# A change to a kernel

A Trainium2 kernel in raw Bass. Each change is traced through the code before it is run; then its result is given, and at the end why.

## The inputs

From the reference program:

~~~python
kernel_name = 'mk_gnn_resnorm_d1_gnn_r8_62d724'
~~~

The reference program's inputs, by name, type and shape:

~~~text
x: float32 [8192, 256]
src: int32 [131072]
dst: int32 [131072]
edge_attr_64: float32 [131072, 64]
L0_gnn_w_e: float32 [64, 256]
L0_gnn_b_e: float32 [256]
L0_gnn_w1: float32 [256, 256]
L0_gnn_b1: float32 [256]
L0_gnn_w2: float32 [256, 256]
L0_gnn_b2: float32 [256]
L0_gnn_bn1_g: float32 [256]
L0_gnn_bn1_b: float32 [256]
L0_gnn_in_w: float32 [768, 256]
L0_gnn_in_b: float32 [768]
L0_gnn_out_w: float32 [256, 256]
L0_gnn_out_b: float32 [256]
L0_gnn_bn2_g: float32 [256]
L0_gnn_bn2_b: float32 [256]
L0_gnn_m_w1: float32 [256, 512]
L0_gnn_m_b1: float32 [512]
L0_gnn_m_w2: float32 [512, 256]
L0_gnn_m_b2: float32 [256]
L0_gnn_bn3_g: float32 [256]
L0_gnn_bn3_b: float32 [256]
~~~

## The kernel

This version passes the check below. Parts that the changes do not touch are left out, as marked.

~~~python
from contextlib import ExitStack
import concourse.bass as bass
from concourse import mybir
fp32 = mybir.dt.float32
f32r = mybir.dt.float32r
i32 = mybir.dt.int32
ALU = mybir.AluOpType
ACT = mybir.ActivationFunctionType
AX = mybir.AxisListType
N, C, E, ED = 8192, 256, 131072, 64
H, NPG = 4, 32
DH = C // H
CC = C // 128
P = 128
TG = 8
GE = TG * P
NG = E // GE
PG = TG // 2
NP = NG * PG
IT = 32
GI = NG // IT
TI = GI * PG // 2
ND = NP // 2
NB = N // IT
NX = 8
NM = 8
NEA = 3
AHEAD = 3
XB = 16
XB_ROWS = N // XB // P
XB_PAIR = XB * PG + 16
SLACK = 1
BN_SCALE = 1.0 / (1.0 + 1e-5) ** 0.5
LN_EPS = 1e-5
PER = N // NG
V_INB, V_B1, V_B2, V_G1, V_A1, V_OB, V_G2, V_A2, V_MB1, V_MB2, V_G3, V_A3 = (
    0, 6, 8, 10, 12, 14, 16, 18, 20, 24, 26, 28)
NV = 30
NODE_TURNS = 13
LAST_START = ND + 3
NODE_START = [TI * (j + 2) - 1 for j in range(IT - 1)] + [LAST_START]
TURNS = LAST_START + NODE_TURNS
EA_PE = XB_PAIR // PG + 1
def nodes_in(turn):
    return [(j, turn - at) for j, at in enumerate(NODE_START) if 0 <= turn - at < NODE_TURNS]
def heads_in(turn):
    return [(i, turn - TI * i + 1) for i in range(IT) if 0 <= turn - TI * i + 1 < 2 * TI]
class Kept:
    pass
def gnn_layer(nc, t, out):
    k = Kept()
    k.t, k.out = t, out
    k.sum_dram = nc.dram_tensor("sum_dram", (N, C), fp32, kind="Internal").ap()
    k.oT_dram = nc.dram_tensor("oT_dram", (IT, P, CC, NB), fp32, kind="Internal").ap()
    k.xb_dram = nc.dram_tensor("xb_dram", (N, C), fp32, kind="Internal").ap()
    with ExitStack() as ctx:
        def sb(name, shape, dt=fp32):
            return ctx.enter_context(nc.sbuf_tensor(name, shape, dt))
        k.bank = [ctx.enter_context(nc.psum_tensor(f"bank{n}", [P, 512], fp32)) for n in range(6)]
        k.EA, k.G = k.bank[0:4], k.bank[4]
        k.both = ctx.enter_context(nc.psum_tensor("both", [P, 1024], fp32))
        k.X = [k.both[:, 0:512], k.bank[5], k.both[:, 512:1024]]
        k.aggT = sb("aggT", [P, CC, N])
        k.ident, k.iota = sb("ident", [P, P]), sb("iota", [P, P])
        k.even, k.eps = sb("even", [P, 1]), sb("eps", [P, 1])
        k.vecT = sb("vecT", [P, NV])
        k.s12 = sb("s12", [P, 8])
        k.c0, k.c3, k.mb1 = sb("c0", [P, CC]), sb("c3", [P, CC]), sb("mb1", [P, 4])
        k.fold = sb("fold", [P, CC])
        k.base_i, k.bad_i = sb("base_i", [P, P], i32), sb("bad_i", [P, 1], i32)
        k.lohi = sb("lohi", [P, 6])
        k.srcs = sb("srcs", [P, NG * TG], i32)
        k.rel = sb("rel", [P, NG, TG])
        k.we = sb("we", [P, C])
        k.be_rows, k.be_hl = sb("be_rows", [P, C]), sb("be_hl", [P, C], f32r)
        k.be_ones = sb("be_ones", [P, P], f32r)
        k.xrow = sb("xrow", [P, 2, XB_ROWS, C])
        k.iwT, k.owT = sb("iwT", [P, CC, 3 * C]), sb("owT", [P, CC, C])
        k.w1, k.w2 = sb("w1", [P, CC, C]), sb("w2", [P, CC, C])
        k.m1, k.m2 = sb("m1", [P, CC, 2 * C]), sb("m2", [P, 4, C])
        k.xg = sb("xg", [P, NX, 2 * C])
        k.ea = sb("ea", [P, NEA, 4 * P])
        k.mh, k.ml = sb("mh", [P, NM, 2 * C], f32r), sb("ml", [P, NM, 2 * C], f32r)
        k.onehot = sb("onehot", [P, 2, TG, P], f32r)
        k.agg = sb("agg", [P, C])
        k.xT = sb("xT", [P, 3, CC, NB])
        k.qT, k.kT = sb("qT", [P, CC, NB]), sb("kT", [P, CC, NB])
        k.vn = sb("vn", [P, 2, C])
        k.dif, k.probT = sb("dif", [P, 2 * H, NPG]), sb("probT", [P, 2 * H, P])
        k.ex = k.prob = k.dif
        k.mx, k.sm, k.rs = sb("mx", [P, 2 * H]), sb("sm", [P, 2 * H]), sb("rs", [P, 2 * H])
        k.oT = sb("oT", [P, 2, CC, NB])
        k.h1, k.o, k.z = sb("h1", [P, CC, NB]), sb("o", [P, CC, NB]), sb("z", [P, CC, NB])
        k.h2 = sb("h2", [P, 4, NB])
        k.xn, k.y = sb("xn", [P, 2, 2, C]), sb("y", [P, 1, 2, C])
        k.dst_g = k.h2[:, :, :].rearrange("p c n -> p (c n)").bitcast(i32)
        k.dst_p = k.oT[:, :, :, :].rearrange("p a c (g t) -> p (a c g) t", t=TG).bitcast(i32)
        k.gammas = k.xn[:, :, :, :].rearrange("p a b c -> p (a b) c")[:, 0:3, :]
        k.r = k.y[:, 0, :, :]
        k.stats, k.mv = sb("stats", [P, 2, 6]), sb("mv", [P, 2, 2])
        k.logv, k.root = sb("logv", [P, 2]), sb("root", [P, 2])
        k.rstd, k.fix = sb("rstd", [P, 2]), sb("fix", [P, 2])
        program(nc, k)
def program(nc, k):
    t, EA, G, X = k.t, k.EA, k.G, k.X
    aggT, ident, vecT, s12 = k.aggT, k.ident, k.vecT, k.s12
    xg, ea, mh, ml, onehot = k.xg, k.ea, k.mh, k.ml, k.onehot
    with ExitStack() as ctx:
        def sem(name):
            return ctx.enter_context(nc.semaphore(name))
# ... lines 111 to 122 left out
        s_bias, s_spread = sem("s_biases_made"), sem("s_base_copied")
# ... lines 124 to 129 left out
            "s_group_summed", "s_agg_copied", "s_agg_transposed", "s_agg_added"))
        s_oh = sem("s_onehot_made")
        s_pre = [sem(f"s_agg_preloaded_{n}") for n in range(2)]
        s_xT = [sem(f"s_xT_loaded_{n}") for n in range(3)]
        s_qc, s_v, s_vc = sem("s_q_k_copied"), sem("s_v"), sem("s_v_copied")
        s_sc, s_dif, s_exp, s_prob, s_soft = (sem(n) for n in (
            "s_scores", "s_scores_shifted", "s_exp", "s_probs", "s_softmax_chain"))
        s_av, s_oc = sem("s_attention_out"), sem("s_attention_out_copied")
        s_ost = [sem(f"s_oT_stored_{n}") for n in range(2)]
        s_p1, s_h1, s_p2, s_o, s_z = (sem(n) for n in ("s_w1_product", "s_h1", "s_w2_product",
                                                       "s_out_made", "s_z"))
        s_p3, s_h2, s_p4 = sem("s_m1_product"), sem("s_h2"), sem("s_m2_product")
        s_xn = [sem(f"s_x_rows_{n}") for n in range(2)]
        s_r, s_st, s_mv, s_log, s_root, s_rs, s_y = (sem(n) for n in (
            "s_row", "s_stats", "s_variance", "s_log_variance", "s_root", "s_rstd_chain", "s_y"))
        s_out = [sem(f"s_out_stored_{n}") for n in range(2)]
# ... lines 146 to 149 left out
        out_blocks = k.out.rearrange("(i b p) c -> i p b c", b=2, p=P)
        @block.sync
        def _(sp):
            def load_ea(n):
                if n >= NEA:
                    sp.wait_ge(s_prod, 2 * (n - NEA) + 2)
                sp.dma_start(ea[:, n % NEA, :], t["ea"][n, :, :]).then_inc(s_ea[n % NEA], 16)
            def load_xT(i):
                if i >= 3:
                    sp.wait_ge(s_o, i - 2)
                    sp.wait_ge(s_v, i - 2)
                sp.dma_start(k.xT[:, i % 3, :, :], t["xT"][i, :, :, :]).then_inc(s_xT[i % 3], 16)
            def preload(i):
                if i >= 2:
                    sp.wait_ge(s_pre[i % 2], 16 * (i // 2))
                sp.dma_start(aggT[:, :, i * NB:(i + 1) * NB],
                             t["xT"][i, :, :, :]).then_inc(s_pre[i % 2], 16)
# ... lines 167 to 177 left out
            def load_part(m):
                if m >= 2:
                    sp.wait_ge(s_xbst[m % 2], 16 * (m // 2))
                sp.dma_start(k.xrow[:, m % 2, :, :], x_parts[m, :, :, :]).then_inc(s_xrow[m % 2], 16)
            for m in range(2):
                load_part(m)
            for turn in range(TURNS):
# ... lines 185 to 193 left out
                    load_part(m + 1)
                if p == 3 and i + AHEAD < IT:
                    preload(i + AHEAD)
                if p == 5 and i + 1 < IT:
                    load_xT(i + 1)
                for h, step in heads_in(turn):
                    if step == 11:
                        sp.wait_ge(s_oc, h + 1)
                        sp.dma_start(k.oT_dram[h, :, :, :], k.oT[:, h % 2, :, :]
                                     ).then_inc(s_ost[h % 2], 16)
                for j, step in nodes_in(turn):
                    if step == 4:
                        if j == 0:
                            sp.wait_ge(s_scaled, 1)
                        if j >= 2:
                            sp.wait_ge(s_r, j - 1)
                        sp.dma_start(k.xn[:, j % 2, :, :], x_blocks[j, :, :, :]
                                     ).then_inc(s_xn[j % 2], 16)
                    if step == 12:
                        sp.wait_ge(s_y, j + 1)
                        sp.dma_start(out_blocks[j, :, :, :], k.y[:, 0, :, :]
                                     ).then_inc(s_out[j % 2], 16)
            def stored():
                for n in range(2):
                    sp.wait_ge(s_out[n], 16 * (IT // 2))
                    sp.wait_ge(s_ost[n], 16 * (IT // 2))
            with sp.If(sp.value_load(k.bad_i[0:1, 0:1], min_val=0, max_val=1) > 0):
                stored()
                sp.sem_inc(s_go, 1)
# ... lines 223 to 256 left out
        def _(act):
# ... lines 258 to 287 left out
            def attention(i, step):
                if step == 4:
                    if i == 0:
                        act.wait_ge(s_vec, 16)
                    biased(k.kT, X[0], vecT[:, V_INB + 2:V_INB + 4], ACT.Identity)
                    biased(k.qT, X[2], vecT[:, V_INB:V_INB + 2], ACT.Identity).then_inc(s_qc, 1)
                if step == 6:
                    act.wait_ge(s_dif, i + 1)
                    nc.scalar.activation(k.ex[:, :, :], k.dif[:, :, :], ACT.Exp,
                                         scale=DH ** -0.5).then_inc(s_exp, 1)
                if step == 9:
                    if i == IT - 1:
                        act.wait_ge(s_v, i + 1)
                    nc.scalar.copy(k.vn[:, :, :].rearrange("p b c -> p (b c)"), X[0][:, :]
                                   ).then_inc(s_vc, 1)
                if step == 11:
                    if i == IT - 1:
                        act.wait_ge(s_av, i + 1)
                    if i >= 2:
                        act.wait_ge(s_ost[i % 2], 16 * (i // 2))
                    nc.scalar.copy(k.oT[:, i % 2, :, :].rearrange("p c n -> p (c n)"), X[1][:, :]
                                   ).then_inc(s_oc, 1)
            def node(j, step):
                A, B, L, M, D = (X[1], X[1], X[1], X[2], X[2]) if j < IT - 1 else (
                    EA[0], EA[1], EA[2], EA[0], EA[1])
                if step == 1:
                    if j >= IT - 2:
                        act.wait_ge(s_p1, j + 1)
                    biased(k.h1, A, vecT[:, V_B1:V_B1 + 2], ACT.Relu).then_inc(s_h1, 1)
                if step == 5:
                    act.wait_ge(s_o, j + 1)
                    if j == 0:
                        act.wait_ge(s_bias, 1)
                    if j >= IT - 2:
                        act.wait_ge(s_p4, j)
                    for c in range(CC):
                        ins = nc.scalar.activation(k.z[:, c, :], k.o[:, c, :], ACT.Identity,
                                                   bias=k.c3[:, c:c + 1], scale=s12[:, 4 + c:5 + c])
                    ins.then_inc(s_z, 1)
                if step in (7, 8):
                    half = step - 7
                    if j >= IT - 3:
                        act.wait_ge(s_p3, 2 * j + half + 1)
                    biased(k.h2[:, 2 * half:2 * half + 2, :], (L, M)[half],
                           k.mb1[:, 2 * half:2 * half + 2], ACT.Relu).then_inc(s_h2, 1)
                if step == 11:
                    act.wait_ge(s_mv, j + 1)
                    if j >= IT - 3:
                        act.wait_ge(s_rs, 3 * j)
                    nc.scalar.activation(k.logv[:, :], k.mv[:, :, 1], ACT.Ln, bias=k.eps[:, 0:1]
                                         ).then_inc(s_log, 1)
                    act.wait_ge(s_log, j + 1)
                    nc.scalar.activation(k.root[:, :], k.logv[:, :], ACT.Exp, scale=-0.5
                                         ).then_inc(s_root, 1)
# ... lines 342 to 364 left out
        def _(dve):
            made = [0]
            def step_of(ins):
                ins.then_inc(s_own, 1)
                made[0] += 1
            def settle():
                dve.wait_ge(s_own, made[0])
# ... lines 372 to 412 left out
            settle()
            nc.vector.tensor_copy(k.bad_i[:, :], span).then_inc(s_spread, 1)
            def weights(turn):
                if turn == 1:
                    dve.wait_ge(s_gam, 16)
                    dve.wait_ge(s_ow, 16)
                    dve.wait_ge(s_w2, 16)
                    dve.wait_ge(s_m2, 16)
                    for n, (w, blocks) in enumerate(((k.w2, CC), (k.owT, CC), (k.m2, 4))):
                        ins = nc.vector.scalar_tensor_tensor(
                            w[:, :, :], w[:, :, :], BN_SCALE,
                            k.gammas[:, n:n + 1, :].to_broadcast([P, blocks, C]),
                            ALU.mult, ALU.mult)
                    ins.then_inc(s_scaled, 1)
                    dve.wait_ge(s_vec, 16)
                    for n, v in enumerate((V_G1, V_G2, V_G3)):
                        ins = nc.vector.tensor_scalar(s12[:, 2 * n:2 * n + 2], vecT[:, v:v + 2],
                                                      BN_SCALE, None, ALU.mult)
                    step_of(ins)
                if turn == 2:
                    settle()
                    nc.vector.tensor_tensor(s12[:, 6:8], s12[:, 0:2], s12[:, 2:4], ALU.add)
                    nc.vector.tensor_tensor(k.c0[:, :], s12[:, 0:2], vecT[:, V_B2:V_B2 + 2],
                                            ALU.mult)
                    nc.vector.tensor_tensor(k.fold[:, :], s12[:, 2:4], vecT[:, V_OB:V_OB + 2],
                                            ALU.mult)
                    step_of(nc.vector.tensor_tensor(k.c3[:, :], vecT[:, V_A1:V_A1 + 2],
                                                    vecT[:, V_A2:V_A2 + 2], ALU.add))
                    settle()
                    step_of(nc.vector.tensor_tensor(k.c0[:, :], k.c0[:, :], k.fold[:, :], ALU.add))
                    settle()
                    step_of(nc.vector.tensor_tensor(k.c0[:, :], k.c0[:, :], k.c3[:, :], ALU.add))
                    settle()
                    dve.wait_ge(s_fold, 1)
                    nc.vector.tensor_tensor(k.c0[:, :], k.c0[:, :], X[1][:, 0:2], ALU.add
                                            ).then_inc(s_c0, 1)
                    dve.wait_ge(s_c0, 1)
                    step_of(nc.vector.tensor_tensor(k.c3[:, :], k.c0[:, :],
                                                    vecT[:, V_MB2:V_MB2 + 2], ALU.add))
                    settle()
                    step_of(nc.vector.tensor_tensor(k.c3[:, :], k.c3[:, :], s12[:, 4:6], ALU.mult))
                    settle()
                    nc.vector.tensor_tensor(k.c3[:, :], k.c3[:, :], vecT[:, V_A3:V_A3 + 2],
                                            ALU.add)
                if turn == 3:
                    dve.wait_ge(s_mc, 1)
                    nc.vector.tensor_tensor(k.mb1[:, :], X[1][:, 4:8], vecT[:, V_MB1:V_MB1 + 4],
                                            ALU.add).then_inc(s_bias, 1)
            def low(q):
                dve.wait_ge(s_mh, q + 1)
                nc.vector.scalar_tensor_tensor(ml[:, q % NM, :], EA[q % 4][:, :], 0.0,
                                               mh[:, q % NM, :].bitcast(fp32), ALU.max,
                                               ALU.subtract).then_inc(s_ml, 1)
# ... lines 466 to 491 left out
            def attention(i, step):
                quarter = [slice(n * NPG, (n + 1) * NPG) for n in range(P // NPG)]
                scores = k.both[:, :].rearrange("p (h n) -> p h n", n=P)
                if step == 5:
                    dve.wait_ge(s_sc, i + 1)
                    for g in quarter:
                        ins = nc.vector.tensor_reduce(k.mx[g, :], scores[g, :, g], AX.X, ALU.max)
                    ins.then_inc(s_soft, 1)
                    dve.wait_ge(s_soft, 4 * i + 1)
                    for g in quarter:
                        ins = nc.vector.tensor_tensor(
                            k.dif[g, :, :], scores[g, :, g],
                            k.mx[g, :].unsqueeze(2).to_broadcast([NPG, 2 * H, NPG]), ALU.subtract)
                    ins.then_inc(s_dif, 1)
                if step == 7:
                    if i == IT - 1:
                        dve.wait_ge(s_exp, i + 1)
                    nc.vector.tensor_reduce(k.sm[:, :], k.ex[:, :, :], AX.X, ALU.add
                                            ).then_inc(s_soft, 1)
                    dve.wait_ge(s_soft, 4 * i + 2)
                    nc.vector.reciprocal(k.rs[:, :], k.sm[:, :]).then_inc(s_soft, 1)
                    dve.wait_ge(s_soft, 4 * i + 3)
                    nc.vector.tensor_tensor(k.prob[:, :, :], k.ex[:, :, :],
                                            k.rs[:, :].unsqueeze(2).to_broadcast([P, 2 * H, NPG]),
                                            ALU.mult).then_inc(s_soft, 1)
                    dve.wait_ge(s_soft, 4 * i + 4)
                    for g in quarter:
                        ins = nc.vector.transpose(k.probT[g, :, g], k.prob[g, :, :])
                    ins.then_inc(s_prob, 1)
            def node(j, step):
                B, D = (X[1], X[2]) if j < IT - 1 else (EA[1], EA[1])
                if step == 4:
                    dve.wait_ge(s_p2, j + 1)
                    if j >= IT - 2:
                        dve.wait_ge(s_p3, 2 * j)
                        dve.wait_ge(s_z, j)
                    for c in range(CC):
                        ins = nc.vector.scalar_tensor_tensor(
                            k.o[:, c, :], k.xT[:, j % 3, c, :], s12[:, 6 + c:7 + c],
                            B[:, c * NB:(c + 1) * NB], ALU.mult, ALU.add)
                    ins.then_inc(s_o, 1)
                if step == 9:
                    dve.wait_ge(s_p4, j + 1)
                    dve.wait_ge(s_xn[j % 2], 16 * (j // 2 + 1))
                    if j >= 1:
                        dve.wait_ge(s_out[(j - 1) % 2], 16 * ((j + 1) // 2))
                    nc.vector.tensor_tensor(k.r[:, :, :].rearrange("p b c -> p (b c)"), D[:, :],
                                            k.xn[:, j % 2, :, :].rearrange("p b c -> p (b c)"),
                                            ALU.add).then_inc(s_r, 1)
                if step == 10:
                    dve.wait_ge(s_r, j + 1)
                    for b in range(2):
                        ins = nc.vector.bn_stats(k.stats[:, b, :], k.r[:, b, :])
                    ins.then_inc(s_st, 1)
                    dve.wait_ge(s_st, j + 1)
                    for b in range(2):
                        ins = nc.vector.bn_aggr(k.mv[:, b, :], k.stats[:, b, :])
                    ins.then_inc(s_mv, 1)
                if step == 11:
                    var = k.mv[:, :, 1]
                    dve.wait_ge(s_root, j + 1)
                    nc.vector.scalar_tensor_tensor(k.fix[:, :], k.root[:, :], -0.5, k.root[:, :],
                                                   ALU.mult, ALU.mult).then_inc(s_rs, 1)
                    dve.wait_ge(s_rs, 3 * j + 1)
                    nc.vector.scalar_tensor_tensor(k.fix[:, :], var, LN_EPS, k.fix[:, :],
                                                   ALU.add, ALU.mult).then_inc(s_rs, 1)
                    dve.wait_ge(s_rs, 3 * j + 2)
                    nc.vector.scalar_tensor_tensor(k.rstd[:, :], k.fix[:, :], 1.5, k.root[:, :],
                                                   ALU.add, ALU.mult).then_inc(s_rs, 1)
                    dve.wait_ge(s_rs, 3 * j + 3)
                    for b in range(2):
                        ins = nc.vector.tensor_scalar(k.y[:, 0, b, :], k.r[:, b, :],
                                                      k.mv[:, b, 0:1], k.rstd[:, b:b + 1],
                                                      ALU.subtract, ALU.mult)
                    ins.then_inc(s_y, 1)
            add_be(0)
            make_onehot(0)
            for turn in range(TURNS):
# ... lines 570 to 578 left out
                for q in (a, b):
                    if q < NP:
                        low(q)
                if turn < TI:
                    weights(turn)
                for i, step in heads_in(turn):
                    attention(i, step)
                for j, step in nodes_in(turn):
# ... lines 587 to 589 left out
                general_vector(nc, k, g, dve)
        @block.tensor
        def _(pe):
            def product(to, blocks, stationary, moving, start=True, stop=True):
                for c in range(blocks):
                    ins = nc.tensor.matmul(to, stationary(c), moving(c),
                                           start=start and c == 0, stop=stop and c == blocks - 1)
                return ins
            pe.wait_ge(s_ident, 2)
            for b in EA:
# ... lines 600 to 629 left out
            def sum_group(n):
                if n == NG - 1:
                    pe.wait_ge(s_ml, NP)
                    pe.wait_ge(s_added, n)
                else:
                    pe.wait_ge(s_oh, n + 2)
                for tile in range(TG):
                    q, two = PG * n + tile // 2, tile % 2
                    for half in (mh, ml):
                        ins = nc.tensor.matmul(G[:, 0:C], onehot[:, n % 2, tile, :],
                                               half[:, q % NM, two * C:(two + 1) * C],
                                               start=tile == 0 and half is mh,
                                               stop=tile == TG - 1 and half is ml)
                ins.then_inc(s_seg, 1)
            def transpose_agg(n):
                pe.wait_ge(s_agg, n + 1)
                for c in range(CC):
                    ins = nc.tensor.transpose(G[:, c * P:(c + 1) * P],
                                              k.agg[:, c * P:(c + 1) * P], ident[:, :])
                ins.then_inc(s_aggT, 1)
            def weights(turn):
                if turn == 2:
                    pe.wait_ge(s_scaled, 1)
                    pe.wait_ge(s_vec, 16)
                    for b in range(CC):
                        ins = product(X[1][:, b:b + 1], CC,
                                      lambda c: k.owT[:, c, b * P:(b + 1) * P],
                                      lambda c: vecT[:, V_INB + 4 + c:V_INB + 5 + c])
                    ins.then_inc(s_fold, 1)
                if turn == 3:
                    pe.wait_ge(s_c0, 1)
                    pe.wait_ge(s_m1, 16)
                    for b in range(4):
                        ins = product(X[1][:, 4 + b:5 + b], CC,
                                      lambda c: k.m1[:, c, b * P:(b + 1) * P],
                                      lambda c: k.c0[:, c:c + 1])
                    ins.then_inc(s_mc, 1)
            def attention(i, step):
                xT = k.xT[:, i % 3, :, :]
                if step in (2, 3):
                    if step == 2:
                        pe.wait_ge(s_xT[i % 3], 16 * (i // 3 + 1))
                    if step == 3 and i >= 3:
                        pe.wait_ge(s_r, i - 2)
                    for n, b in ((1, 0),) if step == 2 else ((1, 1), (0, 0), (0, 1)):
                        if i == 0 and step == 2:
                            pe.wait_ge(s_in, 16)
                            pe.wait_ge(s_spread, 1)
                        if i >= 1 and step == 2:
                            pe.wait_ge(s_vc, i)
                        o = n * C + b * P
                        product((X[2], X[0])[n][:, b * NB:(b + 1) * NB], CC,
                                lambda c: k.iwT[:, c, o:o + P], lambda c: xT[:, c, :])
                if step == 5:
                    pe.wait_ge(s_qc, i + 1)
                    for b in range(2):
                        row = slice(b * P, (b + 1) * P)
                        for h in range(H):
                            at, c = DH * (h % 2), h // 2
                            col = (2 * b + c) * P
                            ins = nc.tensor.matmul(X[2 * (h % 2)][:, col:col + P],
                                                   k.qT[at:at + DH, c, row], k.kT[at:at + DH, c, row],
                                                   start=True, stop=True)
                    ins.then_inc(s_sc, 1)
                if step in (7, 8):
                    b = step - 7
                    if b == 0:
                        pe.wait_ge(s_dif, i + 1)
                    ins = product(X[0][:, b * C:(b + 1) * C], CC,
                                  lambda c: xT[:, c, b * P:(b + 1) * P],
                                  lambda c: k.iwT[:, c, 2 * C:3 * C])
                    if b == 1:
                        ins.then_inc(s_v, 1)
                if step == 10:
                    if i == IT - 1:
                        pe.wait_ge(s_prob, i + 1)
                    if i >= 1:
                        pe.wait_ge(s_h1, i)
                    pe.wait_ge(s_vc, i + 1)
                    for b in range(2):
                        for h in range(H):
                            at, col = DH * (h % 2), h // 2 * NB + b * P
                            ins = nc.tensor.matmul(X[1][at:at + DH, col:col + P],
                                                   k.vn[:, b, h * DH:(h + 1) * DH],
                                                   k.probT[:, H * (h % 2) + 2 * b + h // 2, :],
                                                   start=True, stop=True)
                    ins.then_inc(s_av, 1)
            def node(j, step):
                A, B, L, M, D = (X[1], X[1], X[1], X[2], X[2]) if j < IT - 1 else (
                    EA[0], EA[1], EA[2], EA[0], EA[1])
                if step == 0:
                    if j == 0:
                        pe.wait_ge(s_w1, 16)
                    if j >= 1:
                        pe.wait_ge(s_h2, 2 * min(j, IT - 2) - 1)
                    pe.wait_ge(s_added, min(GI * (j + 1) + SLACK, NG))
                    for b in range(CC):
                        ins = product(A[:, b * NB:(b + 1) * NB], CC,
                                      lambda c: k.w1[:, c, b * P:(b + 1) * P],
                                      lambda c: aggT[:, c, j * NB:(j + 1) * NB])
                    ins.then_inc(s_p1, 1)
                if step == 4:
                    if j >= IT - 2:
                        pe.wait_ge(s_h1, j + 1)
                    pe.wait_ge(s_oc, min(j + 2, IT))
                    for b in range(CC):
                        to = B[:, b * NB:(b + 1) * NB]
                        product(to, CC, lambda c: k.owT[:, c, b * P:(b + 1) * P],
                                lambda c: k.oT[:, j % 2, c, :], stop=False)
                        ins = product(to, CC, lambda c: k.w2[:, c, b * P:(b + 1) * P],
                                      lambda c: k.h1[:, c, :], start=False)
                    ins.then_inc(s_p2, 1)
                if step in (6, 7):
                    half = step - 6
                    if half == 0:
                        pe.wait_ge(s_o, j + 1)
                    if j >= IT - 2 and half == 1:
                        pe.wait_ge(s_r, IT - 2)
                        pe.wait_ge(s_dif, IT)
                    for b in range(2):
                        col = (2 * half + b) * P
                        ins = product((L, M)[half][:, b * NB:(b + 1) * NB], CC,
                                      lambda c: k.m1[:, c, col:col + P], lambda c: k.o[:, c, :])
                    ins.then_inc(s_p3, 1)
                if step == 9:
                    if j >= IT - 3:
                        pe.wait_ge(s_z, j + 1)
                    pe.wait_ge(s_h2, 2 * j + 2)
                    for b in range(2):
                        row = slice(b * P, (b + 1) * P)
                        to = D[:, b * C:(b + 1) * C]
                        product(to, 4, lambda c: k.h2[:, c, row], lambda c: k.m2[:, c, :],
                                stop=False)
                        for c in range(CC):
                            ins = nc.tensor.matmul(to[:, c * P:(c + 1) * P], k.z[:, c, row],
                                                   ident[:, :], start=False, stop=c == CC - 1)
                    ins.then_inc(s_p4, 1)
            for turn in range(TURNS):
                if turn < ND:
                    products(turn)
                if turn % 2 == 1 and 3 <= turn <= 2 * NG + 1:
                    sum_group(turn // 2 - 1)
                if turn % 2 == 0 and 4 <= turn < 2 * NG + 4:
                    transpose_agg(turn // 2 - 2)
                if turn < TI:
                    weights(turn)
                for i, step in heads_in(turn):
                    attention(i, step)
                for j, step in nodes_in(turn):
# ... lines 779 to 782 left out
class General:
    TILES, BLOCKS = E // P, N // P
# ... lines 785 to 791 left out
        self.turn, self.block, self.blockT, self.placed, self.wl = (sem(n) for n in (
            "s_general_turn", "s_block_loaded", "s_block_transposed", "s_block_placed",
            "s_we_rows"))
        self.nl, self.p1, self.h1, self.p2, self.o, self.z = (sem(n) for n in (
            "s_g_loaded", "s_g_w1", "s_g_h1", "s_g_w2", "s_g_out", "s_g_z"))
        self.p3, self.h2, self.p4, self.norm, self.y, self.out = (sem(n) for n in (
            "s_g_m1", "s_g_h2", "s_g_m2", "s_g_norm", "s_g_y", "s_g_stored"))
# ... lines 799 to 807 left out
        b.dst_f, b.to_f, b.earlier = (rows[:, 4, n:n + 1] for n in range(3))
# ... lines 809 to 821 left out
        for to, of in ((b.src_i, t["src"]), (b.dst_i, t["dst"])):
# ... lines 823 to 830 left out
    out_blocks = k.out.rearrange("(i b p) c -> i p b c", b=2, p=P)
# ... lines 832 to 866 left out
    b, X = General.buffers(k), k.X
# ... lines 868 to 892 left out
    b, X, bank = General.buffers(k), k.X, k.bank
# ... lines 894 to 967 left out
    b, X, bank, ident = General.buffers(k), k.X, k.bank, k.ident
# ... lines 969 to 986 left out
    def product(to, blocks, stationary, moving, start=True, stop=True):
        for c in range(blocks):
            ins = nc.tensor.matmul(to, stationary(c), moving(c), start=start and c == 0,
                                   stop=stop and c == blocks - 1)
        return ins
# ... lines 992 to 1026 left out
def kernel(**inputs):
# ... lines 1028 to 1055 left out
    for name, a in laid.items():
        a = np.ascontiguousarray(a)
        arrays[f"in_{name}_dram"] = a
        t[name] = nc.dram_tensor(f"in_{name}_dram", a.shape, _mybir.dt.from_np(a.dtype),
                                 kind="ExternalInput").ap()
    out = nc.dram_tensor("out_0_dram", (N, C), fp32, kind="ExternalOutput").ap()
# ... lines 1062 to 1065 left out
~~~

## The check

Each version is built for the chip and then run in the instruction-level simulator with its race detector on. The run must end, and the outputs must be finite and agree with the reference within bounds. A version can fail by a data race, a semaphore race, a deadlock, NaN or inf, wrong values, a read of memory that it has not written, or a refusal by the build. The simulator fills memory that was never written with NaN and refuses most reads of bytes that still belong to an earlier tile. The race detector takes semaphore waits and drains, with what follows from them, as order. Queue order serves between TensorE's matmuls and transposes, except in the row-tile case below; on another engine it does not order a compute instruction's write after an earlier compute instruction's read, whatever the distance. It also counts as data races, when nothing orders them, two engines on one PSUM bank and 32-partition quadrant, reads included; two matmuls from different row tiles of one tiling mode into one bank and quadrant; and two Pool instructions in which different Q7 cores both read or both write the same 16 partitions, the cores being counted from each operand's start partition. A wait on an engine's compute instruction covers its earlier compute instructions. Most reads of SBUF or PSUM bytes last written under another tensor's name are refused, padding included.

## Change 1, to the kernel above

~~~diff
--- before.py
+++ after.py
@@ -37,14 +37,29 @@
     0, 6, 8, 10, 12, 14, 16, 18, 20, 24, 26, 28)
 NV = 30
 NODE_TURNS = 13
-LAST_START = ND + 3
-NODE_START = [TI * (j + 2) - 1 for j in range(IT - 1)] + [LAST_START]
-TURNS = LAST_START + NODE_TURNS
+LAST = {
+    ND - 3: ((IT - 2, 0),),
+    ND - 2: ((IT - 2, 1),),
+    ND - 1: ((IT - 2, 4),),
+    ND: ((IT - 2, 5), (IT - 2, 6), (IT - 2, 7), (IT - 2, 8)),
+    ND + 1: ((IT - 2, 14),),
+    ND + 2: ((IT - 1, 3), (IT - 1, 0), (IT - 1, 1), (IT - 2, 9), (IT - 1, 4), (IT - 2, 10),
+             (IT - 1, 5), (IT - 2, 11), (IT - 2, 12), (IT - 1, 6), (IT - 1, 7), (IT - 1, 8),
+             (IT - 1, 9), (IT - 1, 10), (IT - 1, 11), (IT - 1, 12)),
+}
+TURNS = ND + 3
+NXT, NOT = 4, 3
+FIRST = ((2, 3), (4,), (5,), (6, 12), (7, 9), (10,), (11,))
+SCALE_TURN, FOLD_TURN, BIAS_TURN = 9, 11, 12
 EA_PE = XB_PAIR // PG + 1
 def nodes_in(turn):
-    return [(j, turn - at) for j, at in enumerate(NODE_START) if 0 <= turn - at < NODE_TURNS]
+    steps = [(j, turn - TI * (j + 2) + 3) for j in range(IT - 2)]
+    return [(j, step) for j, step in steps if 0 <= step < NODE_TURNS] + list(LAST.get(turn, ()))
 def heads_in(turn):
-    return [(i, turn - TI * i + 1) for i in range(IT) if 0 <= turn - TI * i + 1 < 2 * TI]
+    first = [(i, step) for i in range(2) if 0 <= turn - 4 * i < len(FIRST)
+             for step in FIRST[turn - 4 * i]]
+    steps = [(i, turn - TI * i + 11) for i in range(2, IT)]
+    return first + [(i, step) for i, step in steps if 0 <= step < 12]
 class Kept:
     pass
 def gnn_layer(nc, t, out):
@@ -83,18 +98,20 @@
         k.mh, k.ml = sb("mh", [P, NM, 2 * C], f32r), sb("ml", [P, NM, 2 * C], f32r)
         k.onehot = sb("onehot", [P, 2, TG, P], f32r)
         k.agg = sb("agg", [P, C])
-        k.xT = sb("xT", [P, 3, CC, NB])
+        k.xT = sb("xT", [P, NXT, CC, NB])
         k.qT, k.kT = sb("qT", [P, CC, NB]), sb("kT", [P, CC, NB])
         k.vn = sb("vn", [P, 2, C])
         k.dif, k.probT = sb("dif", [P, 2 * H, NPG]), sb("probT", [P, 2 * H, P])
         k.ex = k.prob = k.dif
         k.mx, k.sm, k.rs = sb("mx", [P, 2 * H]), sb("sm", [P, 2 * H]), sb("rs", [P, 2 * H])
-        k.oT = sb("oT", [P, 2, CC, NB])
-        k.h1, k.o, k.z = sb("h1", [P, CC, NB]), sb("o", [P, CC, NB]), sb("z", [P, CC, NB])
+        k.oT = sb("oT", [P, NOT, CC, NB])
+        k.h1, k.z = sb("h1", [P, CC, NB]), sb("z", [P, CC, NB])
+        k.o = k.h1
         k.h2 = sb("h2", [P, 4, NB])
-        k.xn, k.y = sb("xn", [P, 2, 2, C]), sb("y", [P, 1, 2, C])
+        k.xn = sb("xn", [P, 2, 2, C])
+        k.y = k.xn
         k.dst_g = k.h2[:, :, :].rearrange("p c n -> p (c n)").bitcast(i32)
-        k.dst_p = k.oT[:, :, :, :].rearrange("p a c (g t) -> p (a c g) t", t=TG).bitcast(i32)
+        k.dst_p = k.oT[:, 0:2, :, :].rearrange("p a c (g t) -> p (a c g) t", t=TG).bitcast(i32)
         k.gammas = k.xn[:, :, :, :].rearrange("p a b c -> p (a b) c")[:, 0:3, :]
         k.r = k.y[:, 0, :, :]
         k.stats, k.mv = sb("stats", [P, 2, 6]), sb("mv", [P, 2, 2])
@@ -130,12 +147,12 @@
             "s_group_summed", "s_agg_copied", "s_agg_transposed", "s_agg_added"))
         s_oh = sem("s_onehot_made")
         s_pre = [sem(f"s_agg_preloaded_{n}") for n in range(2)]
-        s_xT = [sem(f"s_xT_loaded_{n}") for n in range(3)]
+        s_xT = [sem(f"s_xT_loaded_{n}") for n in range(NXT)]
         s_qc, s_v, s_vc = sem("s_q_k_copied"), sem("s_v"), sem("s_v_copied")
         s_sc, s_dif, s_exp, s_prob, s_soft = (sem(n) for n in (
             "s_scores", "s_scores_shifted", "s_exp", "s_probs", "s_softmax_chain"))
         s_av, s_oc = sem("s_attention_out"), sem("s_attention_out_copied")
-        s_ost = [sem(f"s_oT_stored_{n}") for n in range(2)]
+        s_ost = [sem(f"s_oT_stored_{n}") for n in range(NOT)]
         s_p1, s_h1, s_p2, s_o, s_z = (sem(n) for n in ("s_w1_product", "s_h1", "s_w2_product",
                                                        "s_out_made", "s_z"))
         s_p3, s_h2, s_p4 = sem("s_m1_product"), sem("s_h2"), sem("s_m2_product")
@@ -155,10 +172,11 @@
                     sp.wait_ge(s_prod, 2 * (n - NEA) + 2)
                 sp.dma_start(ea[:, n % NEA, :], t["ea"][n, :, :]).then_inc(s_ea[n % NEA], 16)
             def load_xT(i):
-                if i >= 3:
-                    sp.wait_ge(s_o, i - 2)
-                    sp.wait_ge(s_v, i - 2)
-                sp.dma_start(k.xT[:, i % 3, :, :], t["xT"][i, :, :, :]).then_inc(s_xT[i % 3], 16)
+                if i >= NXT:
+                    sp.wait_ge(s_o, i - NXT + 1)
+                    sp.wait_ge(s_v, i - NXT + 1)
+                sp.dma_start(k.xT[:, i % NXT, :, :], t["xT"][i, :, :, :]
+                             ).then_inc(s_xT[i % NXT], 16)
             def preload(i):
                 if i >= 2:
                     sp.wait_ge(s_pre[i % 2], 16 * (i // 2))
@@ -194,29 +212,32 @@
                     load_part(m + 1)
                 if p == 3 and i + AHEAD < IT:
                     preload(i + AHEAD)
-                if p == 5 and i + 1 < IT:
-                    load_xT(i + 1)
+                if turn == 0:
+                    load_xT(1)
+                if p == 3 and i + 2 < IT:
+                    load_xT(i + 2)
                 for h, step in heads_in(turn):
                     if step == 11:
                         sp.wait_ge(s_oc, h + 1)
-                        sp.dma_start(k.oT_dram[h, :, :, :], k.oT[:, h % 2, :, :]
-                                     ).then_inc(s_ost[h % 2], 16)
+                        sp.dma_start(k.oT_dram[h, :, :, :], k.oT[:, h % NOT, :, :]
+                                     ).then_inc(s_ost[h % NOT], 16)
                 for j, step in nodes_in(turn):
                     if step == 4:
                         if j == 0:
                             sp.wait_ge(s_scaled, 1)
                         if j >= 2:
-                            sp.wait_ge(s_r, j - 1)
+                            sp.wait_ge(s_out[j % 2], 16 * (j // 2))
                         sp.dma_start(k.xn[:, j % 2, :, :], x_blocks[j, :, :, :]
                                      ).then_inc(s_xn[j % 2], 16)
                     if step == 12:
                         sp.wait_ge(s_y, j + 1)
-                        sp.dma_start(out_blocks[j, :, :, :], k.y[:, 0, :, :]
+                        sp.dma_start(out_blocks[j, :, :, :], k.y[:, j % 2, :, :]
                                      ).then_inc(s_out[j % 2], 16)
             def stored():
                 for n in range(2):
                     sp.wait_ge(s_out[n], 16 * (IT // 2))
-                    sp.wait_ge(s_ost[n], 16 * (IT // 2))
+                for n in range(NOT):
+                    sp.wait_ge(s_ost[n], 16 * ((IT - n + NOT - 1) // NOT))
             with sp.If(sp.value_load(k.bad_i[0:1, 0:1], min_val=0, max_val=1) > 0):
                 stored()
                 sp.sem_inc(s_go, 1)
@@ -298,14 +319,15 @@
                 if step == 9:
                     if i == IT - 1:
                         act.wait_ge(s_v, i + 1)
-                    nc.scalar.copy(k.vn[:, :, :].rearrange("p b c -> p (b c)"), X[0][:, :]
+                    nc.scalar.copy(k.vn[:, :, :].rearrange("p b c -> p (b c)"),
+                                   X[1 if i < 2 else 0][:, :]
                                    ).then_inc(s_vc, 1)
                 if step == 11:
                     if i == IT - 1:
                         act.wait_ge(s_av, i + 1)
-                    if i >= 2:
-                        act.wait_ge(s_ost[i % 2], 16 * (i // 2))
-                    nc.scalar.copy(k.oT[:, i % 2, :, :].rearrange("p c n -> p (c n)"), X[1][:, :]
+                    if i >= NOT:
+                        act.wait_ge(s_ost[i % NOT], 16 * (i // NOT))
+                    nc.scalar.copy(k.oT[:, i % NOT, :, :].rearrange("p c n -> p (c n)"), X[1][:, :]
                                    ).then_inc(s_oc, 1)
             def node(j, step):
                 A, B, L, M, D = (X[1], X[1], X[1], X[2], X[2]) if j < IT - 1 else (
@@ -413,7 +435,7 @@
             settle()
             nc.vector.tensor_copy(k.bad_i[:, :], span).then_inc(s_spread, 1)
             def weights(turn):
-                if turn == 1:
+                if turn == SCALE_TURN:
                     dve.wait_ge(s_gam, 16)
                     dve.wait_ge(s_ow, 16)
                     dve.wait_ge(s_w2, 16)
@@ -429,7 +451,7 @@
                         ins = nc.vector.tensor_scalar(s12[:, 2 * n:2 * n + 2], vecT[:, v:v + 2],
                                                       BN_SCALE, None, ALU.mult)
                     step_of(ins)
-                if turn == 2:
+                if turn == FOLD_TURN:
                     settle()
                     nc.vector.tensor_tensor(s12[:, 6:8], s12[:, 0:2], s12[:, 2:4], ALU.add)
                     nc.vector.tensor_tensor(k.c0[:, :], s12[:, 0:2], vecT[:, V_B2:V_B2 + 2],
@@ -454,7 +476,7 @@
                     settle()
                     nc.vector.tensor_tensor(k.c3[:, :], k.c3[:, :], vecT[:, V_A3:V_A3 + 2],
                                             ALU.add)
-                if turn == 3:
+                if turn == BIAS_TURN:
                     dve.wait_ge(s_mc, 1)
                     nc.vector.tensor_tensor(k.mb1[:, :], X[1][:, 4:8], vecT[:, V_MB1:V_MB1 + 4],
                                             ALU.add).then_inc(s_bias, 1)
@@ -520,6 +542,7 @@
                     ins.then_inc(s_prob, 1)
             def node(j, step):
                 B, D = (X[1], X[2]) if j < IT - 1 else (EA[1], EA[1])
+                row = k.y[:, j % 2, :, :]
                 if step == 4:
                     dve.wait_ge(s_p2, j + 1)
                     if j >= IT - 2:
@@ -527,21 +550,18 @@
                         dve.wait_ge(s_z, j)
                     for c in range(CC):
                         ins = nc.vector.scalar_tensor_tensor(
-                            k.o[:, c, :], k.xT[:, j % 3, c, :], s12[:, 6 + c:7 + c],
+                            k.o[:, c, :], k.xT[:, j % NXT, c, :], s12[:, 6 + c:7 + c],
                             B[:, c * NB:(c + 1) * NB], ALU.mult, ALU.add)
                     ins.then_inc(s_o, 1)
                 if step == 9:
                     dve.wait_ge(s_p4, j + 1)
                     dve.wait_ge(s_xn[j % 2], 16 * (j // 2 + 1))
-                    if j >= 1:
-                        dve.wait_ge(s_out[(j - 1) % 2], 16 * ((j + 1) // 2))
-                    nc.vector.tensor_tensor(k.r[:, :, :].rearrange("p b c -> p (b c)"), D[:, :],
-                                            k.xn[:, j % 2, :, :].rearrange("p b c -> p (b c)"),
-                                            ALU.add).then_inc(s_r, 1)
+                    nc.vector.tensor_tensor(row.rearrange("p b c -> p (b c)"), D[:, :],
+                                            row.rearrange("p b c -> p (b c)"), ALU.add).then_inc(s_r, 1)
                 if step == 10:
                     dve.wait_ge(s_r, j + 1)
                     for b in range(2):
-                        ins = nc.vector.bn_stats(k.stats[:, b, :], k.r[:, b, :])
+                        ins = nc.vector.bn_stats(k.stats[:, b, :], row[:, b, :])
                     ins.then_inc(s_st, 1)
                     dve.wait_ge(s_st, j + 1)
                     for b in range(2):
@@ -560,7 +580,7 @@
                                                    ALU.add, ALU.mult).then_inc(s_rs, 1)
                     dve.wait_ge(s_rs, 3 * j + 3)
                     for b in range(2):
-                        ins = nc.vector.tensor_scalar(k.y[:, 0, b, :], k.r[:, b, :],
+                        ins = nc.vector.tensor_scalar(row[:, b, :], row[:, b, :],
                                                       k.mv[:, b, 0:1], k.rstd[:, b:b + 1],
                                                       ALU.subtract, ALU.mult)
                     ins.then_inc(s_y, 1)
@@ -579,8 +599,7 @@
                 for q in (a, b):
                     if q < NP:
                         low(q)
-                if turn < TI:
-                    weights(turn)
+                weights(turn)
                 for i, step in heads_in(turn):
                     attention(i, step)
                 for j, step in nodes_in(turn):
@@ -590,10 +609,11 @@
                 general_vector(nc, k, g, dve)
         @block.tensor
         def _(pe):
-            def product(to, blocks, stationary, moving, start=True, stop=True):
+            def product(to, blocks, stationary, moving, start=True, stop=True, skip=False):
                 for c in range(blocks):
                     ins = nc.tensor.matmul(to, stationary(c), moving(c),
-                                           start=start and c == 0, stop=stop and c == blocks - 1)
+                                           start=start and c == 0, stop=stop and c == blocks - 1,
+                                           skip_group_check=skip)
                 return ins
             pe.wait_ge(s_ident, 2)
             for b in EA:
@@ -648,15 +668,16 @@
                                               k.agg[:, c * P:(c + 1) * P], ident[:, :])
                 ins.then_inc(s_aggT, 1)
             def weights(turn):
-                if turn == 2:
+                if turn == FOLD_TURN:
                     pe.wait_ge(s_scaled, 1)
                     pe.wait_ge(s_vec, 16)
+                    pe.wait_ge(s_oc, 2)
                     for b in range(CC):
                         ins = product(X[1][:, b:b + 1], CC,
                                       lambda c: k.owT[:, c, b * P:(b + 1) * P],
                                       lambda c: vecT[:, V_INB + 4 + c:V_INB + 5 + c])
                     ins.then_inc(s_fold, 1)
-                if turn == 3:
+                if turn == BIAS_TURN:
                     pe.wait_ge(s_c0, 1)
                     pe.wait_ge(s_m1, 16)
                     for b in range(4):
@@ -665,17 +686,19 @@
                                       lambda c: k.c0[:, c:c + 1])
                     ins.then_inc(s_mc, 1)
             def attention(i, step):
-                xT = k.xT[:, i % 3, :, :]
+                xT = k.xT[:, i % NXT, :, :]
                 if step in (2, 3):
                     if step == 2:
-                        pe.wait_ge(s_xT[i % 3], 16 * (i // 3 + 1))
-                    if step == 3 and i >= 3:
-                        pe.wait_ge(s_r, i - 2)
+                        pe.wait_ge(s_xT[i % NXT], 16 * (i // NXT + 1))
+                    if step == 3 and i >= 4:
+                        pe.wait_ge(s_r, i - 3)
                     for n, b in ((1, 0),) if step == 2 else ((1, 1), (0, 0), (0, 1)):
                         if i == 0 and step == 2:
                             pe.wait_ge(s_in, 16)
                             pe.wait_ge(s_spread, 1)
-                        if i >= 1 and step == 2:
+                        if i in (1, 2) and step == 2:
+                            pe.wait_ge(s_dif, i)
+                        if i >= 3 and step == 2:
                             pe.wait_ge(s_vc, i)
                         o = n * C + b * P
                         product((X[2], X[0])[n][:, b * NB:(b + 1) * NB], CC,
@@ -691,7 +714,7 @@
                                                    k.qT[at:at + DH, c, row], k.kT[at:at + DH, c, row],
                                                    start=True, stop=True)
                     ins.then_inc(s_sc, 1)
-                if step in (7, 8):
+                if step in (7, 8) and i >= 2:
                     b = step - 7
                     if b == 0:
                         pe.wait_ge(s_dif, i + 1)
@@ -700,11 +723,19 @@
                                   lambda c: k.iwT[:, c, 2 * C:3 * C])
                     if b == 1:
                         ins.then_inc(s_v, 1)
+                if step == 12:
+                    if i == 1:
+                        pe.wait_ge(s_oc, 1)
+                    for b in range(2):
+                        ins = product(X[1][:, b * C:(b + 1) * C], CC,
+                                      lambda c: xT[:, c, b * P:(b + 1) * P],
+                                      lambda c: k.iwT[:, c, 2 * C:3 * C])
+                    ins.then_inc(s_v, 1)
                 if step == 10:
-                    if i == IT - 1:
+                    if i < 2:
                         pe.wait_ge(s_prob, i + 1)
-                    if i >= 1:
-                        pe.wait_ge(s_h1, i)
+                    else:
+                        pe.wait_ge(s_h1, i - 1)
                     pe.wait_ge(s_vc, i + 1)
                     for b in range(2):
                         for h in range(H):
@@ -720,6 +751,7 @@
                 if step == 0:
                     if j == 0:
                         pe.wait_ge(s_w1, 16)
+                        pe.wait_ge(s_bias, 1)
                     if j >= 1:
                         pe.wait_ge(s_h2, 2 * min(j, IT - 2) - 1)
                     pe.wait_ge(s_added, min(GI * (j + 1) + SLACK, NG))
@@ -728,16 +760,36 @@
                                       lambda c: k.w1[:, c, b * P:(b + 1) * P],
                                       lambda c: aggT[:, c, j * NB:(j + 1) * NB])
                     ins.then_inc(s_p1, 1)
+                def from_attention(b, start=True):
+                    product(B[:, b * NB:(b + 1) * NB], CC,
+                            lambda c: k.owT[:, c, b * P:(b + 1) * P],
+                            lambda c: k.oT[:, j % NOT, c, :], start=start, stop=False,
+                            skip=j == IT - 1)
+                def from_edges(b):
+                    return product(B[:, b * NB:(b + 1) * NB], CC,
+                                   lambda c: k.w2[:, c, b * P:(b + 1) * P],
+                                   lambda c: k.h1[:, c, :], start=False, skip=j == IT - 1)
+                def second_layer(b):
+                    row = slice(b * P, (b + 1) * P)
+                    to = D[:, b * C:(b + 1) * C]
+                    product(to, 4, lambda c: k.h2[:, c, row], lambda c: k.m2[:, c, :], stop=False)
+                    for c in range(CC):
+                        ins = nc.tensor.matmul(to[:, c * P:(c + 1) * P], k.z[:, c, row],
+                                               ident[:, :], start=False, stop=c == CC - 1)
+                    return ins
+                if step == 3 and j == IT - 1:
+                    pe.wait_ge(s_oc, IT)
+                    for b in range(CC):
+                        from_attention(b, start=b == 0)
                 if step == 4:
                     if j >= IT - 2:
                         pe.wait_ge(s_h1, j + 1)
-                    pe.wait_ge(s_oc, min(j + 2, IT))
+                    if j < IT - 1:
+                        pe.wait_ge(s_oc, min(j + 3, IT))
                     for b in range(CC):
-                        to = B[:, b * NB:(b + 1) * NB]
-                        product(to, CC, lambda c: k.owT[:, c, b * P:(b + 1) * P],
-                                lambda c: k.oT[:, j % 2, c, :], stop=False)
-                        ins = product(to, CC, lambda c: k.w2[:, c, b * P:(b + 1) * P],
-                                      lambda c: k.h1[:, c, :], start=False)
+                        if j < IT - 1:
+                            from_attention(b)
+                        ins = from_edges(b)
                     ins.then_inc(s_p2, 1)
                 if step in (6, 7):
                     half = step - 6
@@ -745,25 +797,18 @@
                         pe.wait_ge(s_o, j + 1)
                     if j >= IT - 2 and half == 1:
                         pe.wait_ge(s_r, IT - 2)
-                        pe.wait_ge(s_dif, IT)
                     for b in range(2):
                         col = (2 * half + b) * P
                         ins = product((L, M)[half][:, b * NB:(b + 1) * NB], CC,
                                       lambda c: k.m1[:, c, col:col + P], lambda c: k.o[:, c, :])
                     ins.then_inc(s_p3, 1)
-                if step == 9:
+                if step == 14 or step == 9 and j != IT - 2:
                     if j >= IT - 3:
                         pe.wait_ge(s_z, j + 1)
                     pe.wait_ge(s_h2, 2 * j + 2)
-                    for b in range(2):
-                        row = slice(b * P, (b + 1) * P)
-                        to = D[:, b * C:(b + 1) * C]
-                        product(to, 4, lambda c: k.h2[:, c, row], lambda c: k.m2[:, c, :],
-                                stop=False)
-                        for c in range(CC):
-                            ins = nc.tensor.matmul(to[:, c * P:(c + 1) * P], k.z[:, c, row],
-                                                   ident[:, :], start=False, stop=c == CC - 1)
-                    ins.then_inc(s_p4, 1)
+                    second_layer(0)
+                if step == 9:
+                    second_layer(1).then_inc(s_p4, 1)
             for turn in range(TURNS):
                 if turn < ND:
                     products(turn)
@@ -771,8 +816,7 @@
                     sum_group(turn // 2 - 1)
                 if turn % 2 == 0 and 4 <= turn < 2 * NG + 4:
                     transpose_agg(turn // 2 - 2)
-                if turn < TI:
-                    weights(turn)
+                weights(turn)
                 for i, step in heads_in(turn):
                     attention(i, step)
                 for j, step in nodes_in(turn):
~~~

### Trace

1. The diff in order.
 - `LAST`, `nodes_in`, `heads_in`: `TURNS` = 259. Node j<30 has step s at turn 8j+13+s; nodes 30 and 31 are hand-placed in turns 253-258. Heads 0 and 1 follow `FIRST`; head i≥2 has step s at 8i-11+s.
 - Buffers: `xT` 4 slots, `oT` 3 slots, `k.o = k.h1`, `k.y = k.xn`, `dst_p` on `oT[:, 0:2]`.
 - Semaphores: four `s_xT`, three `s_ost`.
 - SP: `load_xT` moved; the `xn` load waits `s_out`; new `stored` counts.
 - ACT: v of heads 0-1 is read from `X[1]`; `oT` slots.
 - DVE: constants at turns 9, 11, 12; rows computed in place; the `s_out` wait dropped.
 - PE: `skip`, v into `X[1]` (step 12), changed waits, split steps 3/4 and 14/9.

2. Space. `xT` and `oT` each gain 512×4 = 2048 bytes a partition; `o` and `y` each give up 2048. Net zero. `dst_p` still has 2·2·256 = 1024 elements, equal to `NG * TG`.

3. First heads.
 - Head 0: 2,3 at turn 0; 4 at 1; 5 at 2; 6,12 at 3; 7,9 at 4; 10 at 5; 11 at 6. Head 1 runs four turns later. Head 2 has step 2 at 7 and step 10 at 15.
 - Head 1 rewrites `X[0]`, `X[2]` at turn 4 after `pe.wait_ge(s_dif, i)` with i=1, so the scores of head 0 have been read. Head 2 waits `s_dif` 2.
 - Head 1's v needs `X[1]` free at turn 7: `pe.wait_ge(s_oc, 1)`. Step 10 waits `s_vc` before it overwrites v.
 - ACT's reads at steps 4, 9 and 11 trail PE by one turn without a wait, resting on `high`, which is left out; the gap is the one turn it was.
 - `dif` of head 1 (turn 6) follows `s_sc` 2, issued by PE after `s_prob` 1 at turn 5, so DVE's own earlier reads are ordered.

4. Constants. Fold at turn 11 writes `X[1]` after `pe.wait_ge(s_oc, 2)` (ACT, turn 10) and `s_scaled` (turn 9). The bias product waits `s_c0`, after DVE has read columns 0:2. Node 0 step 0, turn 13, waits `s_bias` 1. Could DVE's wait for `s_fold` block PE's `sum_group(4)` at turn 11? That needs `s_oh` 6; `make_onehot`'s place in the DVE turn is left out, though the former turn 3 had a like pair of waits (DVE's for `s_mc`, PE's for `s_oh`) on an odd turn.

5. Middle trip on `X[1]`, i = j+2.
 - p1 at 8i-3, h1 at 8i-2, head step 10 at 8i-1 behind `s_h1` i-1 (node i-2, the right one), copy at 8i, p2 at 8i+1 behind `s_oc` j+3 = i+1, p3 at 8i+3 behind `s_o`, next p1 at 8i+5 behind `s_h2`.
 - The chain closes at every link.

6. Middle trip on `X[2]`.
 - Second layer at 8j+22, row sum the same turn; head j+4 step 3 at 8j+24 waits `s_r` i-3 = j+1.
 - The m1 half at 8j+20 shares its turn with head j+3 step 7, which waits `s_dif` first.
 - Node 29 at turn 252 has no head 32. The scores of head 31 were covered by PE's `s_dif` 32 at turn 244. Row sum 28 was at turn 246, before the lows of turns 247-251; `products` is left out, but it reuses four EA banks read by `low`, two turns later.

7. `k.o = k.h1`. Does ACT write h1 of j+1 over o of j still being read by ACT's own z?
 - Queue order does not serve for that. PE's p1 of j+1 waits `s_h2` 2(j+1)-1, an ACT instruction after z of j, and ACT's h1 follows that product.
 - For j+1=31 the count is capped at 59, which covers only node 29. Yet PE's step 14 of node 30 at turn 257 waits `s_z` 31 and `s_h2` 62 ahead of p1 of 31, and ACT waits `s_p1` 32. The cap is harmless.
 - DVE writes o after `s_p2`, so h1 has been read. PE's m1 reads precede the next p1 in the same queue.

8. `k.y = k.xn`.
 - `xn[j%2]` reloads after `s_out[j % 2]` = 16·(j//2), the store of j-2. For j=31 that is 240, fifteen odd stores through node 29, at turn 257.
 - Row sum waits `s_xn`; bn_stats waits `s_r`; the in-place normalisation waits `s_rs`, downstream of `s_st`, `s_mv` and `s_root`. The store waits `s_y`.

9. Slots.
 - `load_xT(i+2)` waits `s_o` and `s_v` i-1, naming tile i-2, the former owner of that slot. Taking `i`, `p` as turn//8 and turn%8 (partly unseen), that is turn 8i+3 against node i-2's step 4 at 8i+1; head i+2 reads at 8i+7.
 - `oT`: head i at turn 8i, node i-3 read it at 8i-7, and ACT waits `s_ost` 16·(i//3). `stored` gives 11, 11 and 10, summing to 32.

10. Last turn, EA banks.
 - `sum_group(127)` at 257 waits `s_ml` 512, so all EA readers are done.
 - Step 3 puts both column halves into `EA[1]`, with start only at b=0. The Trainium skill's PSUM page says that the starting matmul clears the bits over the whole bank and quadrants; b=1 therefore finds clear bits and overwrites, and `from_edges` with start=False adds to both halves. A start at b=1 would have lost b=0's sum; the code avoids it.
 - `EA[0]`: p1, ACT reads, PE waits `s_h1` 32, later M. `EA[1]` as D: p3 waited `s_o` 32 first. `EA[2]` is L.
 - Second layer of node 30: half 0 ends wholly at turn 257 before half 1 starts, so clearing loses only finished data's bits.

11. Does turn 258 run round in a cycle?
 - DVE: row 30 (p4 31), o 31 (p2 32, p3 62, z 31), stats 30, then `s_root` 31.
 - ACT: h1 31 (p1 32), z 31 (o 32), then log 30 (mv 31, rs 90). DVE's o 31 and stats 30 precede its root wait, so ACT gets through.
 - PE: step 3, p1, second half of 30, p2, p3, second layer. p1 waits `s_added` 128, whose transpose is earlier in turn 258. `add_agg` is left out; it must run by DVE's turn 258, which the printed lines neither confirm nor refute.
 - SP: load 31, store 30, store 31, all fed.

12. Remaining: `General` uses `k.xn`, `k.y` and `k.o` in unseen lines; it runs only under a flag. Removing `s_prob` at head 31 leaves turn 247, still inside the products' waits, DVE's transpose being at 244.

13. Forecast: no fault in the printed lines. The riskiest new access is ACT's h1 write over o for node 31, closed by `pe.wait_ge(s_z, j + 1)` at step 14 and ACT's `s_p1` wait. What doubt remains lies in the unseen turn of `add_agg`. A pass is the forecast.

Verdict before the run: it passes the check (chance of passing: 77 in 100).

### Result

The version passed the check. It also gave the right result on a Trainium2 chip.

## Why change 1 passed

A near version failed with a data race:

~~~text
PsumBankConflict: PSUM bank conflict (core 0): PE WRITE(bank5) and the earlier Activation READ(bank5) both use PSUM bank 5, partitions 0-31, and nothing orders them: the earlier instruction is Activation instruction #78 and engine PE is only synchronized with Activation instructions through #75.
Prior Instruction I-4602 : ACT TensorCopy out=[dt.float32@oT_set+512:[[1536, 128], [1, 512]]] in=[dt.float32@bank5_set:[[512, 128], [1, 512]]]  update:S[s_attention_out_copied]++1
[cut]
~~~

From that version to this one:

~~~diff
--- before.py
+++ after.py
@@ -610,8 +610,9 @@
         @block.tensor
         def _(pe):
-            def product(to, blocks, stationary, moving, start=True, stop=True):
+            def product(to, blocks, stationary, moving, start=True, stop=True, skip=False):
                 for c in range(blocks):
                     ins = nc.tensor.matmul(to, stationary(c), moving(c),
-                                           start=start and c == 0, stop=stop and c == blocks - 1)
+                                           start=start and c == 0, stop=stop and c == blocks - 1,
+                                           skip_group_check=skip)
                 return ins
             pe.wait_ge(s_ident, 2)
@@ -671,4 +672,5 @@
                     pe.wait_ge(s_scaled, 1)
                     pe.wait_ge(s_vec, 16)
+                    pe.wait_ge(s_oc, 2)
                     for b in range(CC):
                         ins = product(X[1][:, b:b + 1], CC,
@@ -759,12 +761,13 @@
                                       lambda c: aggT[:, c, j * NB:(j + 1) * NB])
                     ins.then_inc(s_p1, 1)
-                def from_attention(b):
+                def from_attention(b, start=True):
                     product(B[:, b * NB:(b + 1) * NB], CC,
                             lambda c: k.owT[:, c, b * P:(b + 1) * P],
-                            lambda c: k.oT[:, j % NOT, c, :], stop=False)
+                            lambda c: k.oT[:, j % NOT, c, :], start=start, stop=False,
+                            skip=j == IT - 1)
                 def from_edges(b):
                     return product(B[:, b * NB:(b + 1) * NB], CC,
                                    lambda c: k.w2[:, c, b * P:(b + 1) * P],
-                                   lambda c: k.h1[:, c, :], start=False)
+                                   lambda c: k.h1[:, c, :], start=False, skip=j == IT - 1)
                 def second_layer(b):
                     row = slice(b * P, (b + 1) * P)
@@ -778,5 +781,5 @@
                     pe.wait_ge(s_oc, IT)
                     for b in range(CC):
-                        from_attention(b)
+                        from_attention(b, start=b == 0)
                 if step == 4:
                     if j >= IT - 2:
~~~

The easiest place to break is bank 5, `X[1]`, when the constants move from turns 1-3 to 9, 11 and 12. At turn 2 the fold product preceded any attention copy: head 0's `X[1]` product and copy came at turns 9 and 10. Now head 1 writes `X[1]` at turn 9, ACT copies it at turn 10, and PE writes it again at turn 11.

`pe.wait_ge(s_oc, 2)` keeps this right: the second increment belongs to head 1's copy.

The near version lacks that line. Its message names an ACT copy from bank5 into `oT_set+512`, which is slot 1 of 512-element slots, incrementing `s_attention_out_copied`; PE was synchronized only through #75, not #78. The PE instruction is not named, but of the lines that differ only this wait concerns bank 5, the others concerning node 31's product in `EA[1]`; so it is the fold product at `FOLD_TURN`. Its waits on `s_scaled` and `s_vec` say nothing of that copy.

The rule stands in the check and the message: two engines on one PSUM bank and quadrant need an order. The Trainium skill's PSUM page says such an overlap raises an error on hardware, so the hazard is real there. No chip run of the near version is shown.

The trace in hindsight. The forecast was right. Step 4 decided it: it closed the fold's write with "`pe.wait_ge(s_oc, 2)` (ACT, turn 10)", the very line the near version lacks. Step 13 ranked another access as riskiest, which changes no fact.

Recounted: `FOLD_TURN` 11, head 1's copy at turn 10, stores 11+11+10 = 32, `s_ml` 512, the cap 59 and the last transpose at turn 258 all agree.

Steps 3 (`high`), 4 (`make_onehot`), 6 and 12 (`products`), 9 (`i`, `p`), 11 (`add_agg`) and 12 (`General`) rested on left-out lines. The pass settles the open doubts about order and deadlock in 4 and 11 on the path that ran; whether the `General` branch ran is not shown.

To carry over. When one-off work in a shared PSUM bank moves to a later turn, find which engine now reads that bank just before it, and check that a wait or drain, or what follows from one, orders the writer after that read.
